# A change to a kernel

A Trainium2 kernel in raw Bass. Each change is traced through the code before it is run; then its result is given, and at the end why.

## The kernel

This version passes the check below. Parts that the changes do not touch are left out, as marked.

~~~python
import concourse.bass as bass
from concourse import mybir
from contextlib import ExitStack
import numpy as np
F32 = mybir.dt.float32
BF16 = mybir.dt.bfloat16
I32 = mybir.dt.int32
F32R = mybir.dt.float32r
ALU = mybir.AluOpType
ACT = mybir.ActivationFunctionType
AX = mybir.AxisListType
B = 16
P = 128
TEXT = 512
PATCHES = 36
S = TEXT + PATCHES
NT = B * S
HALF = S // 2
# ... lines 19 to 22 left out
NGRP = 4
SEG = NT // NGRP
# ... lines 25 to 29 left out
ROUNDS = -(-(TOPK + BLK - 1) // BLK)
# ... lines 31 to 36 left out
ROWW = P + NE
# ... lines 38 to 41 left out
CT = 3
CH = CT * P
TILES = -(-NT // CH) * CT
CHUNKS = TILES // CT
NTP = TILES * P
# ... lines 47 to 59 left out
    at = 0
# ... lines 61 to 67 left out
MTILES = [(0, 128), (128, 128), (256, ROPE - 256)]
LN_TOTALS = {"centred": lambda n: 8 * NGRP, "evacuated": lambda n: 8 * NGRP, "squared": lambda n: 2 * NGRP,
             "var": lambda n: NGRP, "std": lambda n: NGRP * n, "rstd": lambda n: 3 * NGRP * n,
             "bc": lambda n: 4 * NGRP * n, "scaled": lambda n: 4 * NGRP * n, "joined": lambda n: 4 * NGRP * (n - 1), "eps": lambda n: n}
# ... lines 72 to 75 left out
def layernorm(nc, k, H, XN, variants, tag, gain=None):
    sets = NGRP
    with ExitStack() as st:
        sb = lambda n, s, d: st.enter_context(nc.sbuf_tensor(f"{tag}_{n}", s, d))
        ps = lambda n, s: st.enter_context(nc.psum_tensor(f"{tag}_{n}", s, F32))
        nv = len(variants)
        sq = [sb(f"square{g}", [P, S], F32) for g in range(NGRP)]
        rstd = [sb(f"rstd{v}", [P, HALF], F32) for v in range(nv)]
        rstd_parts = [[[sb(f"rstd{v}{part}{i}", [P, HALF], F32R) for part in range(2)] for v in range(nv)] for i in range(2)]
        eps = [sb(f"eps{v}", [P, 1], F32) for v in range(nv)]
        xc_ps = [ps(f"centred{j}", [P, 512]) for j in range(3)]
        var_ps = ps("var", [P, 512])
        bc_ps = [ps(f"bcast{j}", [P, 2, 512]) for j in range(2)]
        centred, evacuated, squared, var_done, std_done, rstd_done, bc_done, scaled, joined, eps_set = (
            k["ln_sems"][n][0] for n in LN_TOTALS)
        (centred0, evacuated0, squared0, var0, std0, rstd0, bc0, scaled0, joined0, eps0) = (k["ln_sems"][n][1] for n in LN_TOTALS)
        for n, total in LN_TOTALS.items():
            k["ln_sems"][n][1] += total(nv)
        for_h = [sb(f"for_h{g}", [P, S], F32) for g in range(NGRP)] if nv == 2 else None
        block = st.enter_context(nc.Block())
        def tokens(t, i, g, j):
            at = (g * NGRP + i) * S + j * HALF
            return t[:, at:at + HALF]
        def whole(t, i, g):
            at = (g * NGRP + i) * S
            return t[:, at:at + S]
        @block.tensor
        def _(pe):
            def center(i, n):
                c = 8 * i + n
                if c >= 3:
                    pe.wait_ge(evacuated, evacuated0 + c - 2)
                nc.tensor.matmul(xc_ps[c % 3][:, 0:HALF], k["center"][:], tokens(H, i, n // 2, n % 2),
                                 start=True, stop=True).then_inc(centred, 1)
# ... lines 110 to 163 left out
            def square(i, g):
                pool.wait_ge(evacuated, evacuated0 + 8 * i + 2 * g + 2)
                if i > 0:
                    pool.wait_ge(var_done, var0 + i)
                nc.gpsimd.tensor_tensor(sq[g][:], whole(XN, i, g), whole(XN, i, g), ALU.mult).then_inc(squared, 1)
# ... lines 169 to 222 left out
        sem = lambda n: nc.alloc_semaphore(f"in_{n}")
# ... lines 224 to 229 left out
        img_in, text_in, const_in, embedded, evacuated, bias_in, cut, laid = (
            sem(n) for n in ("image", "text", "const", "embedded", "evacuated", "bias", "cut", "laid"))
        half = B * PATCHES // 2
        Hb = H[:, 0:NT].rearrange("p (b s) -> p b s", b=B)
        block = st.enter_context(nc.Block())
# ... lines 235 to 256 left out
        def _(act):
            for name, src in consts:
                act.dma_start(k[name][:], x[src]).then_inc(const_in, 16)
            act.wait_ge(const_in, 16 * len(consts))
            at, _ = COLS["tok_b"]
            for j in range(2):
                act.wait_ge(embedded, j + 1)
                nc.scalar.activation(Hb[:, 8 * j:8 * j + 8, 0:PATCHES],
                                     emb[j][:, 0:half].rearrange("p (b s) -> p b s", b=8),
                                     ACT.Identity, bias=k["cols"][:, at:at + 1]).then_inc(evacuated, 1)
        @block.tensor
        def _(pe):
            pe.wait_ge(img_in, 32)
            for j in range(2):
                for t in range(TOK_K):
                    last = nc.tensor.matmul(emb[j][:, 0:half], tok_w[:, t, :], patches[:, t, j * half:(j + 1) * half],
                                            start=t == 0, stop=t == TOK_K - 1)
                last.then_inc(embedded, 1)
# ... lines 275 to 294 left out
def gated_attention(nc, k, x, H, HN, moe_d):
    used = []
    with ExitStack() as st:
        sb = lambda n, s, d=F32: st.enter_context(nc.sbuf_tensor(f"ga_{n}", s, d))
        ps = lambda n, s: st.enter_context(nc.psum_tensor(f"ga_{n}", s, F32))
        sem = lambda n: used.append(nc.alloc_semaphore(f"ga_{n}")) or used[-1]
# ... lines 301 to 329 left out
        met, hs_low, qk_low, w_cut = sem("met"), sem("hs_low"), sem("qk_low"), sem("w_cut")
        tail0, tail = MTILES[2]
# ... lines 332 to 348 left out
        block = st.enter_context(nc.Block())
# ... lines 350 to 595 left out
        def _(dve):
# ... lines 597 to 613 left out
            def tokens_low(b, p):
                dve.wait_ge(hs_ready, b + 1)
                whole = halves(batch(HN, b))
                nc.vector.tensor_tensor(hs[p][1][:], whole, hs[p][0][:], ALU.subtract)
                nc.vector.tensor_tensor(hs_tail[p][1][:, :, 0:tail], whole[:, :, tail0:HALF], hs_tail[p][0][:, :, 0:tail], ALU.subtract).then_inc(hs_low, 1)
            def low_of(b, p, n):
# ... lines 620 to 622 left out
                else:
                    whole = halves(key[:])
# ... lines 625 to 632 left out
            def residual(b):
                dve.wait_ge(w2_ps, b + 1)
                hb = halves(batch(H, b))
# ... lines 636 to 652 left out
            nc.vector.tensor_tensor(W1p[1][:], W1[:], W1p[0][:], ALU.subtract).then_inc(w_cut, 1)
# ... lines 654 to 657 left out
                        nc.vector.tensor_scalar(part[:, :, tail:GAP], halves(k["ident"][:, 0:2 * (GAP - tail)]), 0.0, None, ALU.mult)
# ... lines 659 to 669 left out
    nc.clear_and_free_semaphores(used)
def moe_first(nc, k, x, H, moe_d):
    rows_d, y_d, slots_d = moe_d
    used = []
    with ExitStack() as st:
        sb = lambda n, s, d=F32: st.enter_context(nc.sbuf_tensor(n, s, d))
        gather_idx = sb("slot_tokens", [P, TILES], I32)
        scatter_idx = sb("slot_sums", [P, TILES], I32)
        with ExitStack() as chst:
            XN = chst.enter_context(nc.sbuf_tensor("XN2", [P, NT], F32))
            T = chst.enter_context(nc.sbuf_tensor("probs_by_token", [P, SEGP], F32))
            PR = chst.enter_context(nc.sbuf_tensor("probs_by_expert", [P, SEGP], F32))
            keys = chst.enter_context(nc.sbuf_tensor("prob_keys", [P, SEGP], F32))
            desc = chst.enter_context(nc.sbuf_tensor("token_order", [P, SEGP], F32))
            half_expert = chst.enter_context(nc.sbuf_tensor("half_expert", [P, P], F32))
# ... lines 685 to 692 stand in the diff
def router_norm(nc, k, H, XN, T, PR, keys, desc, half_expert):
    sets = NGRP
    NB32 = SEGP // 32
    first_block = [i * S // 32 for i in range(sets)] + [NB32]
    with ExitStack() as st:
        sb = lambda n, s, d=F32: st.enter_context(nc.sbuf_tensor(f"ln2_{n}", s, d))
        ps = lambda n, s: st.enter_context(nc.psum_tensor(f"ln2_{n}", s, F32))
# ... lines 700 to 703 left out
        sq = [sb(f"square{g}", [P, S]) for g in range(NGRP)]
        rstd = sb("rstd", [P, HALF])
        rstd_parts = [[sb(f"rstd{part}{i}", [P, HALF], F32R) for part in range(2)] for i in range(2)]
        eps = sb("eps", [P, 1])
        xc_ps = [ps(f"centred{j}", [P, 512]) for j in range(2)]
        var_ps = ps("var", [P, 512])
        bc_ps = [ps(f"bcast{j}", [P, 2, 512]) for j in range(2)]
        logits_ps = ps("logits_ps", [P, 512])
        (centred, evacuated, squared, var_done, std_done, rstd_done, bc_done, scaled, eps_set, logits, logits_out, soft,
         shifted, exps, lowered, summed, weighed, cut, numbered) = (k["ln2_sems"][n] for n in LN2_SEMS)
        block = st.enter_context(nc.Block())
        def tokens(t, i, g, j):
            at = (g * NGRP + i) * S + j * HALF
            return t[:, at:at + HALF]
        def whole(t, i, g):
            at = (g * NGRP + i) * S
            return t[:, at:at + S]
# ... lines 721 to 730 left out
        def _(pe):
            def center(i, n):
                c = 8 * i + n
                if c >= 2:
                    pe.wait_ge(evacuated, c - 1)
                nc.tensor.matmul(xc_ps[c % 2][:, 0:HALF], k["center"][:], tokens(H, i, n // 2, n % 2),
                                 start=True, stop=True).then_inc(centred, 1)
            def variance(i):
# ... lines 739 to 749 left out
            def broadcast(i, g):
                m = 4 * i + g
                if g == 0:
                    pe.wait_ge(rstd_done, 3 * i + 3)
                if m >= 2:
                    pe.wait_ge(scaled, m - 1)
                for j in range(2):
                    for half in range(2):
                        last = nc.tensor.matmul(bc_ps[m % 2][:, j, 0:HALF], k["pick_wide"][:, g, j, :],
                                                rstd_parts[i % 2][half][:], start=half == 0, stop=half == 1)
                last.then_inc(bc_done, 1)
# ... lines 761 to 833 left out
        def _(pool):
            def square(i, g):
                pool.wait_ge(evacuated, 8 * i + 2 * g + 2)
                if i > 0:
                    pool.wait_ge(var_done, i)
                nc.gpsimd.tensor_tensor(sq[g][:], whole(XN, i, g), whole(XN, i, g), ALU.mult).then_inc(squared, 1)
# ... lines 840 to 858 left out
        def _(dve):
# ... lines 860 to 864 left out
            def invert(i):
                dve.wait_ge(std_done, i + 1)
                nc.vector.reciprocal(rstd[:], rstd[:]).then_inc(rstd_done, 1)
                dve.wait_ge(rstd_done, 3 * i + 1)
                part_high, part_low = rstd_parts[i % 2]
                nc.vector.tensor_copy(part_high[:], rstd[:]).then_inc(rstd_done, 1)
                dve.wait_ge(rstd_done, 3 * i + 2)
                nc.vector.tensor_tensor(part_low[:], rstd[:], part_high[:], ALU.subtract).then_inc(rstd_done, 1)
            def scale(i):
                for g in range(NGRP):
                    m = 4 * i + g
                    dve.wait_ge(bc_done, m + 1)
                    if g % 2 == 0:
                        dve.wait_ge(squared, 2 * i + g // 2 + 1)
                    nc.vector.tensor_tensor(
                        whole(XN, i, g).rearrange("p (a b) -> p a b", a=2),
                        whole(XN, i, g).rearrange("p (a b) -> p a b", a=2),
                        bc_ps[m % 2][:, :, 0:HALF], ALU.mult).then_inc(scaled, 1)
# ... lines 883 to 887 left out
            def total(i):
                dve.wait_ge(exps, i + 1)
                link(nc.vector.tensor_reduce(at(sm, i), blocks(i), AX.X, ALU.add))
                link(nc.vector.reciprocal(at(rs, i), at(sm, i)))
                dve.sem_inc(summed, 1)
# ... lines 893 to 924 left out
def choose_tokens(nc, k, x, XN, T, PR, keys, desc, half_expert, rows_d, slots_d, gather_idx, scatter_idx, used):
    with ExitStack() as st:
        sb = lambda n, s, d=F32: st.enter_context(nc.sbuf_tensor(f"ct_{n}", s, d))
        ps = lambda n, s: st.enter_context(nc.psum_tensor(f"ct_ps_{n}", s, F32))
        sem = lambda n: used.append(nc.alloc_semaphore(f"ct_s_{n}")) or used[-1]
        GROUPS = [(t, min(4, -(-(NT - t * P) // P))) for t in range(0, TILES, 4)]
        RB = 3
        rows = [sb(f"rows{p}", [P, 4, P]) for p in range(RB)]
# ... lines 933 to 976 left out
        SCALE = 2.0 ** 40
# ... lines 978 to 986 left out
        block = st.enter_context(nc.Block())
# ... lines 988 to 1126 left out
        def _(act):
# ... lines 1128 to 1133 left out
            for c in range(CUTS):
                last = nc.scalar.activation(above[:, c * WIDE:(c + 1) * WIDE], PR[:, c * WIDE:(c + 1) * WIDE], ACT.Sign, bias=neg_thr[:],
                                            scale=SCALE, accum_out=balance[:, c:c + 1])
# ... lines 1137 to 1145 left out
        def _(pe):
            def total(i, counted, summed):
                pe.wait_ge(counted, i + 1)
                nc.tensor.matmul(tot[:, 0:1], k["same_expert"][:], cnt[:], start=True, stop=True).then_inc(summed, 1)
# ... lines 1150 to 1156 left out
            nc.tensor.matmul(blk_ps[:], open_[:], k["ident"][:], start=True, stop=True).then_inc(summed, 1)
# ... lines 1158 to 1168 left out
            nc.tensor.matmul(blk_ps[:], most[:], k["ident"][:], start=True, stop=True).then_inc(summed, 1)
# ... lines 1170 to 1174 left out
                    last = nc.tensor.transpose(row_ps[n % 2][0:q, m * P:(m + 1) * P], XN[:, (t + m) * P:(t + m) * P + q], k["ident"][:])
                last.then_inc(row_turned, 1)
            pe.wait_ge(lists_f, PLANES.bit_length() - 1)
            nc.tensor.transpose(idx_ps[:], lst[:, 0, :], k["ident"][0:TILES, 0:TILES]).then_inc(turned, 1)
        @block.sync
        def _(sp):
            whole = SEG // 32
# ... lines 1182 to 1201 left out
        def _(pool):
            pool.wait_ge(rounds_known, 1)
            steps = nc.gpsimd.value_load(n_round[0:1, 0:1], min_val=1, max_val=ROUNDS)
# ... lines 1205 to 1214 left out
def run_experts(nc, k, x, gather_idx, scatter_idx, rows_d, y_d, used):
    with ExitStack() as st:
        sb = lambda n, s, d=F32: st.enter_context(nc.sbuf_tensor(f"ex_{n}", s, d))
        ps = lambda n, s: st.enter_context(nc.psum_tensor(f"ex_ps_{n}", s, F32))
        sem = lambda n: used.append(nc.alloc_semaphore(f"ex_s_{n}")) or used[-1]
# ... lines 1220 to 1223 left out
        NR, YR, LEAD, RING = 16, 12, 12, 8
        rows = [sb(f"rows{p}", [P, ROWW]) for p in range(NR)]
# ... lines 1226 to 1238 left out
        turned, xt_out, up_done, hid_done, down_done, tile_done, y_out, y_free, padded, shared = (
            sem(n) for n in ("turned", "xt_out", "up_done", "hid_done", "down_done", "tile_done", "y_out", "y_free", "padded", "shared"))
        sums = y_d.rearrange("c r d -> (c r) d")
        block = st.enter_context(nc.Block())
# ... lines 1243 to 1284 left out
        def _(pe):
            def turn(e):
                pe.wait_ge(landed[e % RING], 16 * sum(len(fresh[o]) for o in range(e % RING, e + 1, RING)))
                if e >= 2:
                    pe.wait_ge(xt_out, e - 1)
                for n, t in enumerate(fresh[e]):
                    last = nc.tensor.transpose(xt_ps[e % 2][:, n * P:(n + 1) * P], rows[t % NR][:, 0:P], k["ident"][:])
                last.then_inc(turned, 1)
# ... lines 1293 to 1328 left out
        def _(act):
            at, _ = COLS["up_b"]
            act.wait_ge(padded, 1)
            for e in range(NE):
                act.wait_ge(turned, e + 1)
                n = len(fresh[e]) * P
                nc.scalar.activation(xt[:, fresh[e][0] * P:fresh[e][0] * P + n], xt_ps[e % 2][:, 0:n], ACT.Copy).then_inc(xt_out, 1)
# ... lines 1336 to 1342 left out
        def _(dve):
# ... lines 1344 to 1349 left out
            steps = 0
            for t in range(TILES):
# ... lines 1352 to 1355 left out
                prob = rows[t % NR][:, P + a:P + a + 1]
                if a != b:
                    nc.vector.tensor_scalar(share[:, 0:1], prob, k["owner"][:, 0, a:a + 1], None, ALU.mult).then_inc(shared, 1)
                    dve.wait_ge(shared, steps + 1)
                    nc.vector.scalar_tensor_tensor(share[:, 1:2], rows[t % NR][:, P + b:P + b + 1], k["owner"][:, 1, a:a + 1],
                                                   share[:, 0:1], ALU.mult, ALU.add).then_inc(shared, 1)
                    dve.wait_ge(shared, steps + 2)
# ... lines 1363 to 1451 stand in the diff
                        pe.wait_ge(squared, squared0 + 2 * i + g // 2 + 1)
# ... lines 1453 to 1465 stand in the diff
                if m >= 2:
                    pe.wait_ge(scaled, scaled0 + m - 1)
                for j in range(2):
                    for part in range(2):
# ... lines 1470 to 1504 stand in the diff
                    pool.wait_ge(var_done, var0 + i)
                nc.gpsimd.tensor_tensor(sq[g][:], whole(XN, i, g), whole(XN, i, g), ALU.mult).then_inc(squared, 1)
# ... lines 1507 to 1523 stand in the diff
                nc.vector.reciprocal(rstd[:], rstd[:]).then_inc(rstd_done, 1)
                dve.wait_ge(rstd_done, n + 1)
                high, low = rstd_parts[i % 2]
                nc.vector.tensor_copy(high[:], rstd[:]).then_inc(rstd_done, 1)
                dve.wait_ge(rstd_done, n + 2)
                nc.vector.tensor_tensor(low[:], rstd[:], high[:], ALU.subtract).then_inc(rstd_done, 1)
            def scale(i, g):
                m = 4 * i + g
                dve.wait_ge(bc_done, bc0 + m + 1)
                if g % 2 == 0:
                    dve.wait_ge(squared, squared0 + 2 * i + g // 2 + 1)
                dst = whole(XN, i, g).rearrange("p (a b) -> p a b", a=2)
                nc.vector.scalar_tensor_tensor(dst, dst, 0.0, bc_ps[m % 2][:, :, 0:HALF], ALU.max, ALU.mult).then_inc(scaled, 1)
            def land(n):
                i, g = divmod(n, NGRP)
# ... lines 1539 to 1562 stand in the diff
        scale = sb("scale", [P, 3])
        shift = sb("shift", [P, 3])
# ... lines 1565 to 1571 stand in the diff
    with ExitStack() as st:
        sb = lambda n, s, d=F32: st.enter_context(nc.sbuf_tensor(f"pq_{n}", s, d))
        sem = lambda n: st.enter_context(nc.semaphore(f"pq_s_{n}"))
        stats = sb("stats", [P, 3, 2 * B, 6])
        mv = sb("mv", [P, 3, 2])
        eps = sb("eps", [P, 1])
        tmp = sb("tmp", [P, 3])
        NQ = 4
        q_ps = [st.enter_context(nc.psum_tensor(f"pq_ps{n}", [P, 2, 512], F32)) for n in range(NQ)]
        projected, kept, counted, met, normed, stats_done, std_done = (
            sem(n) for n in ("projected", "kept", "counted", "met", "normed", "stats", "std"))
        block = st.enter_context(nc.Block())
        @block.tensor
        def _(pe):
            with pe.Fori(0, B // NQ) as i:
                for m in range(NQ):
                    for t in range(3):
                        n = 3 * (NQ * i + m) + t
                        pe.wait_ge(kept, n + 1)
                        pe.sem_inc(met, 1)
                        for j in range(2):
                            for part in range(3):
                                last = nc.tensor.matmul(q_ps[(3 * m + t) % NQ][:, j, 0:HALF], w3[:, part, t * P:(t + 1) * P],
                                                        spikes[:, bass.ds((NQ * i + m) * S + j * HALF, HALF)], start=part == 0, stop=part == 2)
                        last.then_inc(projected, 1)
        @block.scalar
        def _(act):
            act.sem_inc(kept, NQ)
            with act.Fori(0, B // NQ) as i:
                for m in range(NQ):
                    for t in range(3):
                        n = 3 * (NQ * i + m) + t
                        act.wait_ge(projected, n + 1)
                        act.sem_inc(met, 1)
                        nc.scalar.activation(QKV[:, t, bass.ds((NQ * i + m) * S, S)].rearrange("p (a b) -> p a b", a=2),
                                             q_ps[(3 * m + t) % NQ][:, :, 0:HALF], ACT.Copy).then_inc(kept, 1)
            act.wait_ge(stats_done, 1)
            nc.scalar.activation(tmp[:], mv[:, :, 1], ACT.Sqrt, bias=eps[:], scale=1.0).then_inc(std_done, 1)
        @block.vector
        def _(dve):
            nc.vector.memset(eps[:], 1e-5)
            with dve.Fori(0, B // NQ) as i:
                for m in range(NQ):
                    c = NQ * i + m
                    for t in range(3):
                        n = 3 * c + t
                        dve.wait_ge(kept, NQ + n + 1)
                        dve.sem_inc(met, 1)
# ... lines 1620 to 1622 left out
                        last.then_inc(counted, 1)
            dve.wait_ge(counted, 3 * B)
# ... lines 1625 to 1636 left out
def attend(nc, k, x, H, QKV, scale, shift):
    with ExitStack() as st:
        sb = lambda n, s, d=F32: st.enter_context(nc.sbuf_tensor(f"at_{n}", s, d))
        sem = lambda n: st.enter_context(nc.semaphore(f"at_s_{n}"))
        QA = 256
        QR = S - 2 * QA
        KT = 5
        STEPS = 2 * KT
# ... lines 1645 to 1657 left out
        ident = sb("ident", [P, P], BF16)
# ... lines 1659 to 1661 left out
        w3 = sb("w3", [P, 3, P], BF16)
# ... lines 1663 to 1667 left out
        out_ps = [st.enter_context(nc.psum_tensor(f"at_out{j}", [P, 512], F32)) for j in range(2)]
# ... lines 1669 to 1676 left out
        turned = out_ps[0][:, 0:KT * P // 2].bitcast(BF16)
        block = st.enter_context(nc.Block())
# ... lines 1679 to 1700 left out
        def _(sp):
            sp.dma_start(w, x["wproj"]).then_inc(w_in, 16)
            sp.dma_start(headmask[:], x["headmask"]).then_inc(w_in, 16)
# ... lines 1704 to 1839 left out
        def lift(eng, dst, of, by):
            return eng.tensor_scalar(dst, of, by, MAGIC, ALU.mult, ALU.add)
# ... lines 1842 to 1964 left out
            nc.vector.tensor_copy(ident[:], k["ident"][:])
# ... lines 1966 to 1986 left out
        sb = lambda n, s, d=F32: st.enter_context(nc.sbuf_tensor(f"ff_{n}", s, d))
        F = sb("tokens", [P, NTP])
# ... lines 1989 to 1996 left out
    sets = NGRP
    a, eps_value = 1.0 + 1e-5, 1e-10
    groups = [(t, min(16, TILES - t)) for t in range(0, TILES, 16)]
    with ExitStack() as st:
        sb = lambda n, s, d=F32: st.enter_context(nc.sbuf_tensor(f"ln4_{n}", s, d))
        ps = lambda n, s: st.enter_context(nc.psum_tensor(f"ln4_{n}", s, F32))
        sem = lambda n: st.enter_context(nc.semaphore(f"ln4_s_{n}"))
        sq = [sb(f"square{g}", [P, S]) for g in range(NGRP)]
        rstd = sb("rstd", [P, HALF])
        rstd_parts = [[sb(f"rstd{part}{i}", [P, HALF], F32R) for part in range(2)] for i in range(2)]
        eps = sb("eps", [P, 1])
        gates = sb("gates", [P, 32])
        weights = {n: sb(n, list(t.shape)) for n, t in high.items()}
        xc_ps = [ps(f"centred{j}", [P, 512]) for j in range(2)]
        var_ps = ps("var", [P, 512])
        bc_ps = [ps(f"bcast{j}", [P, 2, 512]) for j in range(2)]
        logits_ps = [ps("logits_ps", [P, 512]), var_ps]
        centred, evacuated, squared, var_done, std_done, rstd_done, bc_done, scaled, eps_set = (
            sem(n) for n in ("centred", "evacuated", "squared", "var", "std", "rstd", "bc", "scaled", "eps"))
        gates_in, loaded, affine, gated, turned, split, padded, blanked = (
            sem(n) for n in ("gates_in", "loaded", "affine", "gated", "turned", "split", "padded", "blanked"))
        block = st.enter_context(nc.Block())
        def tokens(t, i, g, j):
            at = (i * NGRP + g) * S + j * HALF
            return t[:, at:at + HALF]
        def whole(t, i, g):
            at = (i * NGRP + g) * S
            return t[:, at:at + S]
        @block.sync
        def _(sp):
            for name in weights:
                sp.dma_start(weights[name][:], x[name]).then_inc(loaded, 16)
            sp.wait_ge(padded, 1)
            sp.dma_start(gates[:, 0:10], x["gates"]).then_inc(gates_in, 16)
            sp.dma_start(grouped_d, x["blank"]).then_inc(blanked, 16)
            sp.wait_ge(loaded, 16 * len(weights))
            sp.wait_ge(gates_in, 16)
            sp.wait_ge(blanked, 16)
        @block.tensor
        def _(pe):
            def center(i, n):
                c = 8 * i + n
                if c >= 2:
                    pe.wait_ge(evacuated, c - 1)
                nc.tensor.matmul(xc_ps[c % 2][:, 0:HALF], k["center"][:], tokens(H, i, n // 2, n % 2),
                                 start=True, stop=True).then_inc(centred, 1)
# ... lines 2043 to 2132 left out
            def square(i, g):
                pool.wait_ge(evacuated, 8 * i + 2 * g + 2)
                if i > 0:
                    pool.wait_ge(var_done, i)
                nc.gpsimd.tensor_tensor(sq[g][:], whole(F, i, g), whole(F, i, g), ALU.mult).then_inc(squared, 1)
# ... lines 2138 to 2155 left out
            def invert(i):
                dve.wait_ge(std_done, i + 1)
                nc.vector.reciprocal(rstd[:], rstd[:]).then_inc(rstd_done, 1)
                dve.wait_ge(rstd_done, 3 * i + 1)
                part_high, part_low = rstd_parts[i % 2]
                nc.vector.tensor_copy(part_high[:], rstd[:]).then_inc(rstd_done, 1)
                dve.wait_ge(rstd_done, 3 * i + 2)
                nc.vector.tensor_tensor(part_low[:], rstd[:], part_high[:], ALU.subtract).then_inc(rstd_done, 1)
            def scale(i):
                for g in range(NGRP):
                    m = 4 * i + g
                    dve.wait_ge(bc_done, m + 1)
                    if g % 2 == 0:
                        dve.wait_ge(squared, 2 * i + g // 2 + 1)
                    nc.vector.tensor_tensor(
                        whole(F, i, g).rearrange("p (a b) -> p a b", a=2),
                        whole(F, i, g).rearrange("p (a b) -> p a b", a=2),
                        bc_ps[m % 2][:, :, 0:HALF], ALU.mult).then_inc(scaled, 1)
            def turn(n):
                t, count = groups[n]
                dve.wait_ge(gated, n + 1)
                nc.vector.transpose(GL[:, t:t + count, :].rearrange("p t e -> p (t e)"), logits_ps[n % 2][:, 0:32 * count]).then_inc(turned, 1)
# ... lines 2178 to 2188 left out
def mix_experts(nc, k, x, H, F, GL, high, low, grouped_d, out):
    with ExitStack() as st:
# ... lines 2191 to 2207 left out
        LOADS, RING = 4, 6
# ... lines 2209 to 2524 left out
            def add(c):
                dve.wait_ge(y_done, c + 1)
                hc = H[:, c * CH:(c + 1) * CH]
                nc.vector.tensor_tensor(hc, hc, e_ps[c % 2][:, 0:CH], ALU.add).then_inc(added, 1)
# ... lines 2529 to 2643 left out
def build(nc, x, out):
    with ExitStack() as ctx:
        sb = lambda n, s, d=F32: ctx.enter_context(nc.sbuf_tensor(n, s, d))
        H = sb("H", [P, NTP])
        k = {"center": sb("center_sb", [P, P]), "mean_rows": sb("mean_rows_sb", [P, 2, 32]), "pick_row": sb("pick_row_sb", [P, 2, P]),
             "pick_wide": sb("pick_wide", [P, NGRP, 2, P], F32R),
             "cols": sb("cols_sb", [P, NCOLS]), "ident": sb("ident_sb", [P, P]), "ones_bf": sb("ones_bf", [P, P], BF16), "b1_v3": sb("b1_v3", [P, EXPAND], BF16),
             "down_b3": sb("down_b3", [P, NE * P], BF16),
             "same_expert": sb("same_expert_sb", [P, P]), "earlier_group": sb("earlier_group_sb", [P, P]),
             "router": sb("router_sb", [P, NE]), "group_row": sb("group_row_sb", [P, 4]), "lanes": sb("lanes_sb", [P, BLK]),
             "owner": sb("owner_sb", [P, 2, NE - 1]), "odd": sb("odd_sb", [P, TILES])}
        k["ln2_sems"] = {n: ctx.enter_context(nc.semaphore(f"ln2_{n}")) for n in LN2_SEMS}
        k["ln3_sems"] = [ctx.enter_context(nc.semaphore(f"ln3_{n}")) for n in ("w_in", "cut", "lifted")]
        k["ln_sems"] = {n: [ctx.enter_context(nc.semaphore(f"ln_{n}")), 0] for n in LN_TOTALS}
        moe_d = (nc.dram_tensor("token_rows", [NROWS, ROWW], F32, kind="Internal").ap(),
                 nc.dram_tensor("moe_sums", [2, NROWS, P], F32, kind="Internal").ap(),
                 nc.dram_tensor("expert_slots", [PLANES * LIST_ROWS, BLK], I32, kind="Internal").ap())
        with ExitStack() as st:
            k["W1"] = st.enter_context(nc.sbuf_tensor("W1_sb", [P, 5 * P], F32))
            k["W2"] = st.enter_context(nc.sbuf_tensor("W2_sb", [P, 2, P], F32))
            load_inputs(nc, x, k, H)
            HN = st.enter_context(nc.sbuf_tensor("HN", [P, NT], F32))
# ... lines 2666 to 2673 stand in the diff
    f = np.float32
    a = {}
    img = np.asarray(inp["x"]).reshape(B, 3, 6, 16, 6, 16).transpose(1, 3, 5, 0, 2, 4)
    a["patches"] = img.reshape(TOK_K, P, B * PATCHES)
    a["text"] = np.asarray(inp["txt"]).transpose(2, 0, 1)
    a["tok_w"] = np.asarray(inp["L0_tok_w"]).T.reshape(TOK_K, P, P)
    a["W1"] = np.asarray(inp["L0_attn_W1"])
    a["W2"] = np.asarray(inp["L0_attn_W2"]).reshape(2, P, P).transpose(1, 0, 2)
# ... lines 2682 to 2763 left out
~~~

## The check

Each version is built for the chip and then run in the instruction-level simulator with its race detector on. The run must end, and the outputs must be finite and agree with the reference within bounds. A version can fail by a data race, a semaphore race, a deadlock, NaN or inf, wrong values, a read of memory that it has not written, or a refusal by the build. The simulator fills memory that was never written with NaN and refuses most reads of bytes that still belong to an earlier tile.

## Change 1, to the kernel above

~~~diff
--- before.py
+++ after.py
@@ -685,8 +685,7 @@
             router_norm(nc, k, H, XN, T, PR, keys, desc, half_expert)
             choose_tokens(nc, k, x, XN, T, PR, keys, desc, half_expert, rows_d, slots_d, gather_idx, scatter_idx, used)
         run_experts(nc, k, x, gather_idx, scatter_idx, rows_d, y_d, used)
-    add_rows(nc, k, H, y_d)
-    nc.clear_and_free_semaphores(used)
+    return y_d, used
 KEY_LOW = 7
 LN2_SEMS = ("centred", "evacuated", "squared", "var", "std", "rstd", "bc", "scaled", "eps", "logits", "logits_out", "soft",
             "shifted", "exps", "centred_t", "summed_t", "weighed_t", "cut", "numbered")
@@ -1363,89 +1362,85 @@
                     steps += 2
                     prob = share[:, 1:2]
                 nc.vector.tensor_scalar(y[t % YR][:], y_ps[t % 3][:, 0:P], prob, None, ALU.mult).then_inc(y_out, 1)
-def add_rows(nc, k, H, y_d):
+MAGIC = float(1 << 23)
+UPWARD = 1.0 + 2.0 ** -23
+def sum_and_norm(nc, k, x, H, XN, spikes, w3, y_d):
+    sets, tag, LAG = NGRP, "ln3", 3
     with ExitStack() as st:
-        sem = lambda n: st.enter_context(nc.semaphore(f"ar_{n}"))
-        NBUF, J = 4, 4
+        sb = lambda n, s, d=F32: st.enter_context(nc.sbuf_tensor(f"{tag}_{n}", s, d))
+        ps = lambda n, s: st.enter_context(nc.psum_tensor(f"{tag}_{n}", s, F32))
+        sem = lambda n: st.enter_context(nc.semaphore(f"{tag}_s_{n}"))
+        NBUF, J, RING = 4, 4, 3
         WIDTH = J * P
-        rows = [[st.enter_context(nc.sbuf_tensor(f"ar_rows{p}{q}", [P, J, P], F32)) for q in range(2)] for p in range(NBUF)]
-        out_ps = [st.enter_context(nc.psum_tensor(f"ar_ps{p}", [P, WIDTH], F32)) for p in range(NBUF)]
-        turned, summed, joined = sem("turned"), sem("summed"), sem("joined")
+        rows = [[sb(f"rows{p}{q}", [P, J, P]) for q in range(2)] for p in range(NBUF)]
+        sq = [sb(f"square{g}", [P, S]) for g in range(NGRP)]
+        rstd = sb("rstd", [P, HALF])
+        rstd_parts = [[sb(f"rstd{part}{i}", [P, HALF], F32R) for part in range(2)] for i in range(2)]
+        eps = sb("eps", [P, 1])
+        w = sb("w", [P, 3 * P])
+        ring = [ps(f"ring{j}", [P, 512]) for j in range(RING)]
+        var_ps = ps("var", [P, 512])
+        bc_ps = [ps(f"bcast{j}", [P, 2, 512]) for j in range(2)]
+        centred, evacuated, squared, var_done, std_done, rstd_done, bc_done, scaled, _, eps_set = (
+            k["ln_sems"][n][0] for n in LN_TOTALS)
+        (centred0, evacuated0, squared0, var0, std0, rstd0, bc0, scaled0, _, eps0) = (k["ln_sems"][n][1] for n in LN_TOTALS)
+        for n, total in LN_TOTALS.items():
+            k["ln_sems"][n][1] += total(1)
+        w_in, cut, lifted = k["ln3_sems"]
+        turned, summed, paired = sem("turned"), sem("summed"), sem("paired")
         loaded = [sem(f"loaded{p}") for p in range(NBUF)]
-        whole = NT // WIDTH
-        tail = NT - whole * WIDTH
-        groups = [(g * WIDTH, P, J) for g in range(whole)] + [(whole * WIDTH, tail, 1)] * (tail > 0)
+        whole_groups = NT // WIDTH
+        rest = NT - whole_groups * WIDTH
+        groups = [(g * WIDTH, P, J) for g in range(whole_groups)] + [(whole_groups * WIDTH, rest, 1)] * (rest > 0)
+        G = len(groups)
+        half_end = [-(-(h + 1) * HALF // WIDTH) for h in range(2 * B)]
+        set_end = [half_end[8 * i + 7] for i in range(sets)]
+        var_step = [e + 1 for e in set_end]
+        invert_step = [e + 2 for e in set_end]
+        scale_step = [[e + 3 + g for g in range(NGRP)] for e in set_end]
+        STEPS = scale_step[-1][-1] + 1
+        halves_at = lambda s: [h for h in range(2 * B) if half_end[h] == s]
+        sets_at = lambda steps, s: [i for i in range(sets) if steps[i] == s]
+        scales_at = lambda s: [(i, g) for i in range(sets) for g in range(NGRP) if scale_step[i][g] == s]
+        uses = [use for s in range(STEPS) for use in [("turn", s)] * (s < G) + [("half", h) for h in halves_at(s)]]
+        use_of = {use: n for n, use in enumerate(uses)}
+        bank_of = lambda kind, n: ring[use_of[kind, n] % RING]
         block = st.enter_context(nc.Block())
+        def tokens(t, h):
+            return t[:, h * HALF:(h + 1) * HALF]
+        def whole(t, i, g):
+            at = (i * NGRP + g) * S
+            return t[:, at:at + S]
         @block.sync
         def _(sp):
             for g, (at, r, j) in enumerate(groups):
                 p = g % NBUF
                 if g >= NBUF:
                     sp.wait_ge(turned, g - NBUF + 1)
+                if g == 1:
+                    sp.dma_start(w[:], x["wqkv"]).then_inc(w_in, 16)
                 for q in range(2):
                     sp.dma_start(rows[p][q][0:r, 0:j, :], y_d[q][at:at + r * j, :].rearrange("(p j) d -> p j d", j=j)).then_inc(loaded[p], 16)
-        @block.gpsimd
-        def _(pool):
-            for g, (at, r, j) in enumerate(groups):
-                p = g % NBUF
-                pool.wait_ge(loaded[p], 32 * (g // NBUF) + 32)
-                nc.gpsimd.tensor_tensor(rows[p][0][0:r, 0:j], rows[p][0][0:r, 0:j], rows[p][1][0:r, 0:j], ALU.add).then_inc(joined, 1)
         @block.tensor
         def _(pe):
-            for g, (at, r, j) in enumerate(groups):
-                p = g % NBUF
-                pe.wait_ge(joined, g + 1)
-                if g >= NBUF:
-                    pe.wait_ge(summed, g - NBUF + 1)
+            def free_bank(kind, n):
+                last_use = use_of[kind, n] - RING
+                if last_use >= 0 and uses[last_use][0] == "turn":
+                    pe.wait_ge(summed, uses[last_use][1] + 1)
+                elif last_use >= 0:
+                    pe.wait_ge(evacuated, evacuated0 + uses[last_use][1] + 1)
+                return bank_of(kind, n)
+            def turn(g):
+                at, r, j = groups[g]
+                pe.wait_ge(paired, g + 1)
+                bank = free_bank("turn", g)
                 for t in range(j):
-                    last = nc.tensor.transpose(out_ps[p][:, t * r:(t + 1) * r], rows[p][0][0:r, t, :], k["ident"][0:r, 0:r])
+                    last = nc.tensor.transpose(bank[:, t * r:(t + 1) * r], rows[g % NBUF][0][0:r, t, :], k["ident"][0:r, 0:r])
                 last.then_inc(turned, 1)
-        @block.vector
-        def _(dve):
-            for g, (at, r, j) in enumerate(groups):
-                p = g % NBUF
-                dve.wait_ge(turned, g + 1)
-                hb = H[:, at:at + r * j].rearrange("d (p j) -> d p j", j=j)
-                nc.vector.tensor_tensor(hb, hb, out_ps[p][:, 0:r * j].rearrange("d (j p) -> d p j", j=j), ALU.add).then_inc(summed, 1)
-MAGIC = float(1 << 23)
-UPWARD = 1.0 + 2.0 ** -23
-def spike_norm(nc, k, x, H, XN, spikes, w3):
-    sets, nv, tag, LAG = NGRP, 1, "ln3", 3
-    with ExitStack() as st:
-        sb = lambda n, s, d: st.enter_context(nc.sbuf_tensor(f"{tag}_{n}", s, d))
-        ps = lambda n, s: st.enter_context(nc.psum_tensor(f"{tag}_{n}", s, F32))
-        sq = [sb(f"square{g}", [P, S], F32) for g in range(NGRP)]
-        rstd = sb("rstd", [P, HALF], F32)
-        rstd_parts = [[sb(f"rstd{part}{i}", [P, HALF], F32R) for part in range(2)] for i in range(2)]
-        eps = sb("eps", [P, 1], F32)
-        w = sb("w", [P, 3 * P], F32)
-        xc_ps = [ps(f"centred{j}", [P, 512]) for j in range(3)]
-        var_ps = ps("var", [P, 512])
-        bc_ps = [ps(f"bcast{j}", [P, 2, 512]) for j in range(2)]
-        centred, evacuated, squared, var_done, std_done, rstd_done, bc_done, scaled, joined, eps_set = (
-            k["ln_sems"][n][0] for n in LN_TOTALS)
-        (centred0, evacuated0, squared0, var0, std0, rstd0, bc0, scaled0, joined0, eps0) = (k["ln_sems"][n][1] for n in LN_TOTALS)
-        for n, total in LN_TOTALS.items():
-            k["ln_sems"][n][1] += total(nv)
-        w_in, cut, lifted = k["ln3_sems"]
-        block = st.enter_context(nc.Block())
-        def tokens(t, i, g, j):
-            at = (g * NGRP + i) * S + j * HALF
-            return t[:, at:at + HALF]
-        def whole(t, i, g):
-            at = (g * NGRP + i) * S
-            return t[:, at:at + S]
-        @block.sync
-        def _(sp):
-            sp.dma_start(w[:], x["wqkv"]).then_inc(w_in, 16)
-        @block.tensor
-        def _(pe):
-            def center(i, n):
-                c = 8 * i + n
-                if c >= 3:
-                    pe.wait_ge(evacuated, evacuated0 + c - 2)
-                nc.tensor.matmul(xc_ps[c % 3][:, 0:HALF], k["center"][:], tokens(H, i, n // 2, n % 2),
-                                 start=True, stop=True).then_inc(centred, 1)
+            def center(h):
+                pe.wait_ge(summed, half_end[h])
+                bank = free_bank("half", h)
+                nc.tensor.matmul(bank[:, 0:HALF], k["center"][:], tokens(H, h), start=True, stop=True).then_inc(centred, 1)
             def variance(i):
                 for g in range(NGRP):
                     if g % 2 == 0:
@@ -1453,13 +1448,12 @@
                     else:
                         pe.wait_ge(evacuated, evacuated0 + 8 * i + 2 * g + 2)
                     if g == 0 and i > 0:
-                        pe.wait_ge(std_done, std0 + nv * i)
+                        pe.wait_ge(std_done, std0 + i)
                     for j in range(2):
                         last = nc.tensor.matmul(var_ps[32 * g:32 * g + 32, 0:HALF], k["mean_rows"][:, j, :],
                                                 sq[g][:, j * HALF:(j + 1) * HALF], start=j == 0, stop=j == 1)
                 last.then_inc(var_done, 1)
-            def broadcast(i, vg):
-                g = vg
+            def broadcast(i, g):
                 m = 4 * i + g
                 if g == 0:
                     pe.wait_ge(rstd_done, rstd0 + 3 * i + 3)
@@ -1470,35 +1464,46 @@
                         last = nc.tensor.matmul(bc_ps[m % 2][:, j, 0:HALF], k["pick_wide"][:, g, j, :],
                                                 rstd_parts[i % 2][part][:], start=part == 0, stop=part == 1)
                 last.then_inc(bc_done, 1)
-            for n in range(8):
-                center(0, n)
-            variance(0)
-            for t in range(sets + 1):
-                for n in range(8):
-                    if t + 1 < sets:
-                        center(t + 1, n)
-                    if t >= 1 and (n + 1) * nv % 2 == 0:
-                        broadcast(t - 1, (n + 1) * nv // 2 - 1)
-                if t + 1 < sets:
-                    variance(t + 1)
+            for s in range(STEPS):
+                if s < G:
+                    turn(s)
+                for i, g in scales_at(s):
+                    broadcast(i, g)
+                for i in sets_at(var_step, s):
+                    variance(i)
+                for h in halves_at(s):
+                    center(h)
         @block.scalar
         def _(act):
-            act.wait_ge(eps_set, eps0 + nv)
-            for i in range(sets):
-                for n in range(8):
-                    g, j = divmod(n, 2)
-                    c = 8 * i + n
-                    act.wait_ge(centred, centred0 + c + 1)
-                    last = nc.scalar.activation(tokens(XN, i, g, j), xc_ps[c % 3][:, 0:HALF], ACT.Copy)
-                    if g % 2 == 1:
-                        last = nc.scalar.activation(sq[g][:, j * HALF:(j + 1) * HALF], xc_ps[c % 3][:, 0:HALF], ACT.Square)
-                    last.then_inc(evacuated, 1)
+            def evacuate(h):
+                i, n = divmod(h, 8)
+                g, j = divmod(n, 2)
+                act.wait_ge(centred, centred0 + h + 1)
+                bank = bank_of("half", h)
+                last = nc.scalar.activation(tokens(XN, h), bank[:, 0:HALF], ACT.Copy)
+                if g % 2 == 1:
+                    if i > 0:
+                        act.wait_ge(var_done, var0 + i)
+                    last = nc.scalar.activation(sq[g][:, j * HALF:(j + 1) * HALF], bank[:, 0:HALF], ACT.Square)
+                last.then_inc(evacuated, 1)
+            def root(i):
                 act.wait_ge(var_done, var0 + i + 1)
                 if i > 0:
-                    act.wait_ge(rstd_done, rstd0 + 3 * nv * i)
+                    act.wait_ge(rstd_done, rstd0 + 3 * i)
                 nc.scalar.activation(rstd[:], var_ps[:, 0:HALF], ACT.Sqrt, bias=eps[:], scale=1.0).then_inc(std_done, 1)
+            act.wait_ge(eps_set, eps0 + 1)
+            for s in range(STEPS):
+                for i in sets_at(var_step, s):
+                    root(i)
+                for h in halves_at(s):
+                    evacuate(h)
         @block.gpsimd
         def _(pool):
+            def pair(g):
+                at, r, j = groups[g]
+                p = g % NBUF
+                pool.wait_ge(loaded[p], 32 * (g // NBUF) + 32)
+                nc.gpsimd.tensor_tensor(rows[p][0][0:r, 0:j], rows[p][0][0:r, 0:j], rows[p][1][0:r, 0:j], ALU.add).then_inc(paired, 1)
             def square(i, g):
                 pool.wait_ge(evacuated, evacuated0 + 8 * i + 2 * g + 2)
                 if i > 0:
@@ -1507,17 +1512,23 @@
             def lift(i, g):
                 pool.wait_ge(scaled, scaled0 + 4 * i + g + 1)
                 nc.gpsimd.tensor_scalar(whole(XN, i, g), whole(XN, i, g), UPWARD, MAGIC, ALU.mult, ALU.add).then_inc(lifted, 1)
-            square(0, 0)
-            square(0, 2)
-            for t in range(sets + 1):
-                for g in (0, 2):
-                    if t + 1 < sets:
-                        square(t + 1, g)
-                    if t >= 1:
-                        lift(t - 1, g)
-                        lift(t - 1, g + 1)
+            pair(0)
+            for s in range(STEPS + 1):
+                if s + 1 < G:
+                    pair(s + 1)
+                for i in range(sets):
+                    for g in (0, 2):
+                        if half_end[8 * i + 2 * g + 1] == s:
+                            square(i, g)
+                for i, g in scales_at(s - 1):
+                    lift(i, g)
         @block.vector
         def _(dve):
+            def add(g):
+                at, r, j = groups[g]
+                dve.wait_ge(turned, g + 1)
+                hb = H[:, at:at + r * j].rearrange("d (p j) -> d p j", j=j)
+                nc.vector.tensor_tensor(hb, hb, bank_of("turn", g)[:, 0:r * j].rearrange("d (j p) -> d p j", j=j), ALU.add).then_inc(summed, 1)
             def invert(i):
                 dve.wait_ge(std_done, std0 + i + 1)
                 n = rstd0 + 3 * i
@@ -1539,24 +1550,27 @@
                 dve.wait_ge(lifted, n + 1)
                 nc.vector.tensor_scalar(whole(spikes, i, g), whole(XN, i, g), MAGIC, 4.0, ALU.subtract, ALU.min)
             nc.vector.memset(eps[:], 1e-5).then_inc(eps_set, 1)
-            dve.wait_ge(w_in, 16)
-            for part in range(3):
-                nc.vector.tensor_copy(w3[:, part, :], w[:]).then_inc(cut, 1)
-                dve.wait_ge(cut, 2 * part + 1)
-                nc.vector.tensor_tensor(w[:], w[:], w3[:, part, :], ALU.subtract).then_inc(cut, 1)
-                dve.wait_ge(cut, 2 * part + 2)
-            invert(0)
-            for t in range(1, sets + 1):
-                if t < sets:
-                    invert(t)
-                for g in range(NGRP):
-                    n = NGRP * (t - 1) + g
-                    scale(t - 1, g)
+            for s in range(STEPS):
+                if s < G:
+                    add(s)
+                for i in sets_at(invert_step, s):
+                    invert(i)
+                if s == 1:
+                    dve.wait_ge(w_in, 16)
+                if s in (1, 2, 3):
+                    part = s - 1
+                    nc.vector.tensor_copy(w3[:, part, :], w[:]).then_inc(cut, 1)
+                    dve.wait_ge(cut, 2 * part + 1)
+                    nc.vector.tensor_tensor(w[:], w[:], w3[:, part, :], ALU.subtract).then_inc(cut, 1)
+                    dve.wait_ge(cut, 2 * part + 2)
+                for i, g in scales_at(s):
+                    scale(i, g)
+                    n = NGRP * i + g
                     if n >= LAG:
                         land(n - LAG)
             for n in range(B - LAG, B):
                 land(n)
-def spiking_attention(nc, k, x, H):
+def spiking_attention(nc, k, x, H, y_d, used):
     with ExitStack() as st:
         sb = lambda n, s, d=F32: st.enter_context(nc.sbuf_tensor(f"sa_{n}", s, d))
         QKV = sb("qkv", [P, 3, NT])
@@ -1565,7 +1579,8 @@
         with ExitStack() as lnst:
             spikes = lnst.enter_context(nc.sbuf_tensor("spikes", [P, NT], BF16))
             w3 = lnst.enter_context(nc.sbuf_tensor("w3", [P, 3, 3 * P], BF16))
-            spike_norm(nc, k, x, H, QKV[:, 0, :], spikes, w3)
+            sum_and_norm(nc, k, x, H, QKV[:, 0, :], spikes, w3, y_d)
+            nc.clear_and_free_semaphores(used)
             project_qkv(nc, k, spikes, w3, QKV, scale, shift)
         attend(nc, k, x, H, QKV, scale, shift)
 def project_qkv(nc, k, spikes, w3, QKV, scale, shift):
@@ -2666,8 +2681,8 @@
             layernorm(nc, k, H, HN, [(1.0, 1e-5), (1.0 + 1e-6, 1e-11)], "ln1",
                       gain=k["cols"][:, COLS["norm"][0]:COLS["norm"][0] + 1])
             gated_attention(nc, k, x, H, HN, moe_d)
-        moe_first(nc, k, x, H, moe_d)
-        spiking_attention(nc, k, x, H)
+        y_d, used = moe_first(nc, k, x, H, moe_d)
+        spiking_attention(nc, k, x, H, y_d, used)
         grouped_d = nc.dram_tensor("by_group", [GTILES * P, GROW], F32, kind="Internal").ap()
         last_ffn(nc, k, x, H, grouped_d, out)
 def _arrays(inp):
~~~

### Trace

1. Hunks in order.
- `moe_first` loses `add_rows` and the clear; it returns `y_d, used`.
- `add_rows` and `spike_norm` merge into `sum_and_norm`: 16 KiB of `rows`, `ring` of 3 PSUM banks, `var_ps`, two double-bank `bc_ps`, and 7 local semaphores.
- Token order changes to `(i * NGRP + g) * S`.
- PE, ACT, Pool and DVE become step loops.
- `w` is loaded at `g == 1`, and its cuts move to DVE steps 1 to 3.
- `spiking_attention` clears `used` after the merged block; `build` passes the two values on.

2. Constants. NT = 8768, HALF = 274, WIDTH = 512, `whole_groups` = 17, `rest` = 64, G = 18. `half_end` runs 1,2,2,3,3,4,4,5 | 5,6,6,7,7,8,9,9 | 10,10,11,11,12,12,13,13 | 14,14,15,15,16,17,17,18. Then `set_end` = 5,9,13,18, `var_step` = 6,10,14,19 and `invert_step` = 7,11,15,20. Scales are at 8-11, 12-15, 16-19 and 21-24, with STEPS = 25.

3. Does a center read H before it is summed? `pe.wait_ge(summed, half_end[h])` for h=0 waits 1, so columns 0..511 are complete and 0..273 are read. For h=14, 4110 columns need 9 groups and the wait is 9. For h=31 it is 18 = G, met after `add(17)` wrote 8704..8767. An `add(s)` running alongside step s writes from 512s upward, beyond every column read by that step's centers. Closed by the same wait.

4. Does the ring rotate safely? Uses: 0 t0, 1 t1, 2 h0, 3 t2, 4 h1, 5 h2, 6 t3, 7 h3, 8 h4. PE issues the turn and then the centers within a step, matching `uses`. Use 3 waits `summed` 1 (t0 read), 5 waits `evacuated` 1 (h0), 6 waits `summed` 3, and 7 waits `evacuated` 2 (h1). Late, step 17 is t17, h29, h30 and step 18 is h31, whose bank was last used by t17, giving `summed` 18. ACT evacuates h in increasing order, so count h+1 names h. Each reader finishes before PE rewrites, so no two engines share a bank. PSUM is 3 + 1 + 4 = 8 banks.

5. Accumulation bits in a shared bank: transposes and centers never accumulate there (`start=True, stop=True`). The Trainium skill's PSUM page says a first matmul clears bits, not data, so the four transposed blocks survive one another.

6. `rows` reuse. SP reloads slot p after `turned >= g - NBUF + 1`. `turned` follows `paired`, which follows Pool's read of `rows[p][1]`. `loaded[p]` carries two DMAs, but Pool waits for 32 per round, the full sum, and the next round is not issued before `turned`. No early completion can fill the count. The last group uses `[0:64, 0:1]` for DMA, pair, transpose and add alike.

7. Is `sq` overwritten before variance reads it? Pool squares run at steps 2,4 | 6,8 | 10,12 | 14,17 and wait `var_done >= var0 + i`. ACT now writes odd `sq` early: h10 (i=1, g=1) is at step 6 and waits `var0 + 1`. PE runs `variance(0)` at step 6 before the centers, so the wait is met. For sets 2 and 3, h18 is at 11 and h26 at 15, after variances at 10 and 14.

8. Variance operands. `variance(0)` waits `squared` 1 and 2 (Pool steps 2 and 4) and `evacuated` 4 and 8 (h7, step 5). `variance(3)` at 19 waits `squared` 8 (step 17) and `evacuated` 32 (h31, step 18). `std_done >= std0 + i` keeps `var_ps` until ACT has read it.

9. Is there a cycle at step 6? PE: `turn(6)` needs `paired` 7, issued by Pool at step 5; then variance, then h9 and h10, needing `summed` 6 from DVE step 5. ACT: `root(0)` waits `var_done` 1, then evacuates h9 and h10. Pool: `pair(7)` goes first, then `square(1,0)` waits `evacuated` 10. It closes in order.
Step 11: PE `turn(11)` uses `pair(11)` of Pool step 10; `broadcast(0,3)` waits `scaled` 2 from DVE step 9. DVE does `add(11)`, `invert(1)` after ACT's root of step 10, `scale(0,3)`, then `land(0)` waiting `lifted` 1, made by Pool step 9. `root(1)` waits `rstd_done` 3 from DVE step 7. All dependencies point to earlier items.
Steps 19-24: `variance(3)`, root at 19, invert at 20, broadcasts from 21 with `scaled` m-1, m=15 waiting 14. Pool reaches step 25 through `range(STEPS + 1)` and issues lift 16; `land(15)` waits 16. Closed.

10. `rstd_parts[i % 2]`: `invert(2)` at DVE step 15 rewrites pair 0. DVE waited `bc_done` 4 in `scale(0,3)` at step 11, so PE's last read is done. `invert(3)` rewrites pair 1 after `bc_done` 8 at step 15. `rstd` is rewritten by ACT only after `3 * i` inversion increments.

11. XN in place: `evacuated`, then `squared` for even g, then `scaled`, then `lifted`, then land. For odd g, `bc_done` follows variance, which waited on the evacuation. ACT's unmarked Copy precedes the marked Square on a queue the skill calls strict FIFO, and the increment is on the last. Spikes are in h order, so `project_qkv` reads the right tokens.

12. Weight cuts: SP issues `w` at g=1 with no earlier wait; DVE step 1 waits `w_in` 16. `cut` goes 1..6 with waits 1..6, one part per step.

13. Counts carried in `ln_sems`: 32 centred, 32 evacuated, 8 squared, 4 var, 4 std, 12 rstd, 16 bc, 16 scaled, 0 joined, 1 eps. These equal `total(1)`.

14. Clear of `used`: its waits belong to blocks that ended before `sum_and_norm`'s block, which never touches them. The 7 local semaphores replace the old 7 in number. The DRAM order of the last scatter against the first `y_d` load rests on lines of `run_experts` left out; SP still loads directly after that block.

15. Space in bytes: H 35328, qkv 105216, spikes 17536, w3 2304, `rows` 16384, sq 8768, rstd with parts 5480, w 1536. Together 192552. Constants with visible size (center, mean_rows, pick_row, pick_wide, ident, ones_bf, same_expert, earlier_group, odd) are 7956, giving 200508 of about 212992. Remaining are `down_b3` (256 NE), `b1_v3`, cols and small tables. NE, EXPAND and NCOLS are not printed. Even NE = 32 with EXPAND = 512 gives 209724, which fits with about 3 KiB; larger values could not be excluded.

16. Weighing. No race, cycle or miscount was found. The riskiest new access is the center reading H while DVE still adds, closed by `pe.wait_ge(summed, half_end[h])`; next is the shared ring, closed by `free_bank`. The residual doubt is SBUF space. The forecast is a pass.

Verdict before the run: it passes the check (chance of passing: 85 in 100).

### Result

The version failed with a semaphore race.

~~~text
SemaphoreRace: Activation (I-6669) increments semaphore 133:pq_s_kept from 0 to 4 but is not ordered after Pool (I-6472), which cleared it: on hardware the increment may land before that and be discarded.
~~~

## Trying a fix

The message sets an increment by Activation (I-6669) on semaphore 133, `pq_s_kept`, against a clear by Pool (I-6472). `act.sem_inc(kept, NQ)` opens its body in `project_qkv` and waits for nothing; NQ = 4 gives "from 0 to 4". Change 1 moved `nc.clear_and_free_semaphores(used)` from before the normalisation block to directly before `project_qkv`, whose `nc.semaphore` calls can then take numbers just freed. 133 is likely one of these. Before, the intervening `spike_norm` used only semaphores allocated in `build`, and its block separated clear from reuse. A repair must restore a whole block between them. Clearing before the call would expose `turned` and `loaded` to the same slip, so the clear belongs after their allocation and before the merged block opens.

~~~diff
--- before.py
+++ after.py
@@ -1365,5 +1365,5 @@
 MAGIC = float(1 << 23)
 UPWARD = 1.0 + 2.0 ** -23
-def sum_and_norm(nc, k, x, H, XN, spikes, w3, y_d):
+def sum_and_norm(nc, k, x, H, XN, spikes, w3, y_d, used):
     sets, tag, LAG = NGRP, "ln3", 3
     with ExitStack() as st:
@@ -1406,4 +1406,5 @@
         use_of = {use: n for n, use in enumerate(uses)}
         bank_of = lambda kind, n: ring[use_of[kind, n] % RING]
+        nc.clear_and_free_semaphores(used)
         block = st.enter_context(nc.Block())
         def tokens(t, h):
@@ -1580,6 +1581,5 @@
             spikes = lnst.enter_context(nc.sbuf_tensor("spikes", [P, NT], BF16))
             w3 = lnst.enter_context(nc.sbuf_tensor("w3", [P, 3, 3 * P], BF16))
-            sum_and_norm(nc, k, x, H, QKV[:, 0, :], spikes, w3, y_d)
-            nc.clear_and_free_semaphores(used)
+            sum_and_norm(nc, k, x, H, QKV[:, 0, :], spikes, w3, y_d, used)
             project_qkv(nc, k, spikes, w3, QKV, scale, shift)
         attend(nc, k, x, H, QKV, scale, shift)
~~~

All seven local semaphores are allocated while `used` is still held, so none can share a number being cleared. Pool clears and then runs the whole merged block, which ends before `project_qkv` can reuse a number. Peak semaphore count and memory do not change. The new risk is clearing directly after the block of `run_experts`, should an increment there still be in flight; its final waits are left out. `gated_attention` already clears after its own block, so a pass is likely. Chance of passing: 88 in 100.

The patched version passed the check.

The pass bears out that moving the explicit clear suffices, in the check only; the patch was not run on a chip. It cures the fault and gives up no part of the merge. "A repair must restore a whole block" is too strong: order after the clear, or a semaphore not just freed, is enough. `loaded` is the plain example: SP's first loads have no wait that puts them after the clear.

## Why change 1 failed

The rule comes from the message: an increment by a semaphore's next owner must be ordered after the clear of that semaphore. Before the change, Activation's `act.wait_ge(var_done, var0 + i + 1)` in `spike_norm` supplied that order: PE increments `var_done` after its wait on `squared`, which Pool increments after the clear. In the patched version Activation's wait on `centred` does so, through `summed`, `turned` and Pool's `paired`.

A chip could be harmed: the Trainium skill's overview says engines synchronise only through semaphores. If the 4 is lost, PE waits at `pe.wait_ge(kept, n + 1)` while Activation waits for `projected`, a hang (not run).

The trace in hindsight. Step 14 stopped short. It said of the clear that "its waits belong to blocks that ended before `sum_and_norm`'s block", and that the seven local semaphores "replace the old 7 in number". It looked back at the old users only, and did not ask whether a freed number was safe for its next owner. It did not weigh that the whole `spike_norm` block used to stand between the clear and `project_qkv`, whereas now no block does.

The diff places the clear on the line before `project_qkv(...)`, and the printed `project_qkv` allocates seven semaphores. Those lines, with the freeing in the call's name and the unguarded `act.sem_inc(kept, NQ)`, pointed to the race. Step 16 then said "No race, cycle or miscount was found", though there was a race on a semaphore of the next block, and forecast a pass. It named SBUF space as the residual doubt, which neither the failure nor the pass of the patched version bears out.

To carry over. When a change moves a semaphore clear or release, or removes the block that followed it, look at the later blocks that may take the freed number: an increment there that neither a wait nor its engine's own order puts after the clear needs such an order, or a semaphore that was not just freed.
